# A change to a kernel

A Trainium2 kernel in raw Bass. Each change is traced through the code before it is run; then its result is given, and at the end why.

## The inputs

From the reference program:

~~~python
kernel_name = 'mk_gps_d2_gnn_r16_e6b60b'
~~~

The reference program's inputs, by name, type and shape:

~~~text
x: float32 [6250, 256]
src: int32 [100000]
dst: int32 [100000]
edge_attr_10: float32 [100000, 10]
edge_attr_4: float32 [100000, 4]
L0_gnn_W1: float32 [256, 1024]
L0_gnn_b1: float32 [1024]
L0_gnn_gamma: float32 [1024]
L0_gnn_beta: float32 [1024]
L0_gnn_W2: float32 [1024, 256]
L0_gnn_b2: float32 [256]
L0_mix_w_norm1: float32 [256]
L0_mix_w_qkv: float32 [256, 768]
L0_mix_w_out: float32 [256, 256]
L0_mix_b_out: float32 [256]
L0_mix_w_norm2: float32 [256]
L0_ffn_router_w1: float32 [256, 128]
L0_ffn_router_b1: float32 [128]
L0_ffn_router_w2: float32 [128, 6]
L0_ffn_router_b2: float32 [6]
L0_ffn_expert_w1: float32 [6, 256, 256]
L0_ffn_expert_b1: float32 [6, 256]
L0_ffn_expert_w2: float32 [6, 256, 256]
L0_ffn_expert_b2: float32 [6, 256]
L0_ffn_expert_w3: float32 [6, 256, 256]
L0_ffn_expert_b3: float32 [6, 256]
L1_gnn_w_00_0: float32 [64, 64]
L1_gnn_w_11_0: float32 [64, 64]
L1_gnn_w_01_1: float32 [64, 64]
L1_gnn_w_10_1: float32 [64, 64]
L1_gnn_fc_w1: float32 [10, 64]
L1_gnn_fc_w2: float32 [64, 1]
L1_mix_Wqkv: float32 [1536, 256]
L1_mix_Wout: float32 [256, 512]
L1_mix_bout: float32 [256]
L1_ffn_Wr: float32 [256, 8]
L1_ffn_br: float32 [8]
L1_ffn_W1: float32 [8, 256, 512]
L1_ffn_b1: float32 [8, 512]
L1_ffn_W2: float32 [8, 512, 256]
L1_ffn_b2: float32 [8, 256]
L1_ffn_gamma: float32 [256]
L1_ffn_beta: float32 [256]
~~~

## The kernel

This version passes the check below. Parts that the changes do not touch are left out, as marked.

~~~python
import math
from contextlib import ExitStack
import concourse.bass as bass
from concourse import mybir
F32 = mybir.dt.float32
I32 = mybir.dt.int32
U32 = mybir.dt.uint32
ALU = mybir.AluOpType
ACT = mybir.ActivationFunctionType
AX = mybir.AxisListType.X
ds = bass.ds
N, D, E = 6250, 256, 100000
P = 128
TN = 125
# ... lines 15 to 26 left out
HID = 1024
# ... lines 28 to 31 left out
NE1, F1 = 8, 512
# ... lines 33 to 53 left out
        self.sem, self.names, self.at = sem, names, 0
    def done(self, ins, name):
        assert self.names[self.at % len(self.names)] == name, (self.names, self.at, name)
        self.at += 1
        ins.then_inc(self.sem, 1)
    def wait(self, eng, i, name):
        value = i * len(self.names) + self.names.index(name) + 1
        if not isinstance(value, int) or value > 0:
            eng.wait_ge(self.sem, value)
# ... lines 63 to 70 left out
    def wait(self, eng, u, h):
        value = 16 * self.per * (h + 1)
        if not isinstance(value, int) or value > 0:
            eng.wait_ge(self.sems[u], value)
def pipeline(eng, n, stages, unroll=2, loop=True):
    deepest = max(lag for _, lag in stages)
    steps = n + deepest
    first = deepest + unroll
    def one(s, k=None):
# ... lines 80 to 86 left out
    if turns < 2 or not loop:
        first, turns = steps, 0
# ... lines 89 to 96 left out
def gps_kernel(nc, A, out):
    top = ExitStack()
    sem_names = iter(range(10000))
    def sem(name):
        return top.enter_context(nc.semaphore(f"{name}_{next(sem_names)}"))
# ... lines 102 to 113 left out
        def sb(self, name, shape, dt=F32):
            return self.ctx.enter_context(nc.sbuf_tensor(f"{self.name}_{name}", shape, dt))
        def sem(self, name):
            self.sems.append(nc.alloc_semaphore(name=f"{self.name}_{name}"))
            return self.sems[-1]
# ... lines 119 to 122 left out
    def sb(name, shape, dt=F32):
        return top.enter_context(nc.sbuf_tensor(name, shape, dt))
    def scratch(name, shape, dt=F32):
# ... lines 126 to 132 left out
    with top:
        ps = top.enter_context(nc.psum_tensor("ps", [P, 8, 512], F32))
# ... lines 135 to 153 left out
        gin_scale = layer0.enter_context(nc.sbuf_tensor("gin_scale", [P, HC], F32))
        gin_bias = layer0.enter_context(nc.sbuf_tensor("gin_bias", [P, HC], F32))
        hid = layer0.enter_context(nc.sbuf_tensor("gin_hid", [P, 2, HC, BN], F32))
# ... lines 157 to 160 left out
        NT, full = 2 * NB, 96
# ... lines 162 to 224 left out
        with Phase("p0") as ph:
# ... lines 226 to 254 left out
            with nc.Block() as block:
                @block.sync
                def _(e):
                    def load_x(b):
                        x_in.start_rows(e, xin[:, PIECES[b], :], spread(A["x"])[:, PIECES[b], :], b)
                    def store_xn(b):
                        e.wait_ge(s_normed, PIECES[b].stop)
                        for part in (slice(0, CUT), slice(CUT, TN)):
                            e.dma_start(spread(xn_d[0:N, :])[part, PIECES[b], :], xn[part, PIECES[b], :]).then_inc(xn_out, 16)
# ... lines 264 to 316 left out
                def _(e):
                    for b, at in enumerate(PIECES):
                        shifted.wait(e, b, "shift")
                        for k in range(at.start, at.stop):
                            e.activation(xn[:, k, :], xin[:, k, :], ACT.Identity,
                                         bias=shift[:, k:k + 1], scale=rs[:, 0, k:k + 1]).then_inc(s_normed, 1)
# ... lines 323 to 329 left out
                    def step(ins):
                        chained(e, ins, s_v, box)
# ... lines 332 to 390 left out
        with Phase("p3f") as ph:
# ... lines 392 to 402 left out
            with nc.Block() as block:
                @block.sync
                def _(e):
                    some = e.value_load(flag0[0:1, 0:1], min_val=0, max_val=E)
                    with e.If(some > 0):
                        e.wait_ge(s_lft, 3)
                        e.dma_start(left_d, lft[:, :]).then_inc(s_own, 16)
                        e.dma_start(rows[:, :, :], xn_d[0:N, :].rearrange("(t p) f -> p t f", p=TN)).then_inc(s_own, 16)
# ... lines 411 to 415 left out
                def _(e):
                    some = e.value_load(flag0[0:1, 0:1], min_val=0, max_val=E)
                    with e.If(some > 0):
                        with e.Fori(0, NTILE) as g:
                            e.tensor_copy(now[:, :], idx[:, ds(g, 1)]).then_inc(s_idx, 1)
# ... lines 421 to 435 left out
                            e.sem_inc(s_held["PE"], 1)
# ... lines 437 to 444 left out
                def _(e):
                    some = e.value_load(flag0[0:1, 0:1], min_val=0, max_val=E)
                    with e.If(some > 0):
# ... lines 448 to 453 left out
                        with e.Fori(0, NTILE) as g:
                            e.memset(start[:, :], -float(TN)).then_inc(s_chain, 1)
                            with e.Fori(0, NT) as w:
# ... lines 457 to 459 left out
                                e.tensor_scalar(off[:, :], lft[:, ds(g, 1)], start[:, 0:1], None,
                                                ALU.subtract).then_inc(s_chain, 1)
# ... lines 462 to 471 left out
        NCH, NV = -(-NTILE // P), P // UU
# ... lines 473 to 504 left out
        with Phase("g1") as ph:
            GB, HR, SR, LEAD, AR = 12, 7, 2, 10, 4
# ... lines 507 to 510 left out
            w1 = ph.sb("w1", [P, DC, HID])
# ... lines 512 to 568 left out
            s_w, s_w1, s_c, s_z, s_d, s_v, s_bn, s_ws, s_set, s_var, s_inv, s_parts, s_wz, s_wm = (
                ph.sem(n) for n in ("w", "w1", "c", "z", "d", "v", "bn", "ws", "set", "var", "inv", "parts", "wz", "wm"))
# ... lines 571 to 600 left out
            s_m, s_one, s_eps = ph.sem("m"), ph.sem("one"), ph.sem("eps")
# ... lines 602 to 620 left out
            silu = ph.steps("silu", "silu")
# ... lines 622 to 655 left out
            with nc.Block() as block:
                @block.sync
                def _(e):
# ... lines 659 to 699 left out
                    def load_rest(i):
# ... lines 701 to 711 left out
                        e.dma_start(w1[:, :, :], chunked(A["L0_gnn_W1"])).then_inc(s_w1, 16)
# ... lines 713 to 742 left out
                def _(e):
# ... lines 744 to 781 left out
                    def root(i):
# ... lines 783 to 786 left out
                        roots.done(e.activation(rr[:, i % AR:i % AR + 1], ss[:, i % AR:i % AR + 1], ACT.Sqrt,
                                                bias=eps[0:TN, 0:1], scale=1.0 / D), "root")
                    def one_plus(i):
                        inverse.wait(e, i, "inv")
                        fin.wait(e, i - 1, "gh")
                        gate.done(e.activation(gw[:, :], wn2[:, :], ACT.Identity, bias=ones[0:TN, 0:1],
                                               scale=rr[:, i % AR:i % AR + 1]), "g")
# ... lines 794 to 826 left out
                def _(e):
# ... lines 828 to 856 left out
                        def step(ins):
                            chained(e, ins, s_split, turns)
# ... lines 859 to 904 left out
                        joined.done(e.tensor_tensor(to, to, ps[:, 2, 0:DC * HEAVY].rearrange("p (c n) -> p c n", c=DC), ALU.add), "add")
# ... lines 906 to 1004 left out
                    def radial(i):
# ... lines 1006 to 1009 left out
                        silu.wait(e, i, "silu")
# ... lines 1011 to 1014 left out
                        rads.done(e.tensor_reduce(rad[:, i * UU:(i + 1) * UU], hwr[:, :, :], AX, ALU.add), "sum")
# ... lines 1016 to 1046 left out
                    def step(ins):
                        chained(e, ins, s_v, box)
# ... lines 1049 to 1057 left out
                    step(e.tensor_tensor(gin_bias[:, :], beta, hmv[:, :, 0], ALU.subtract))
                @block.tensor
                def _(e):
# ... lines 1061 to 1154 left out
                    def product(i):
                        zs.wait(e, i, "qz")
                        if i == ALONE:
                            silu.wait(e, NV - 1, "silu")
# ... lines 1159 to 1165 left out
                    def turn_weights(i):
# ... lines 1167 to 1170 left out
                        for k, m in enumerate(ORDER):
# ... lines 1172 to 1180 left out
                    def hidden_of(i):
# ... lines 1182 to 1185 left out
                        silu.wait(e, i - 1, "silu")
# ... lines 1187 to 1192 left out
                    def turn_h(i):
                        own_in.wait(e, i % SR, i // SR)
                        formed.wait(e, i - 1, "h")
                        if i == 0:
                            xcopy.wait(e, NB - 1, "T")
                            acts.wait(e, NB - 1, "rq")
                            e.wait_ge(s_w1, 16)
# ... lines 1200 to 1205 left out
                    def project_up(q):
                        def stage(i):
# ... lines 1208 to 1211 left out
                            for k in range(2):
                                f = (2 * q + k) * P
                                for c in range(DC):
                                    mm = e.matmul(ps[:, 5 + n % 2, k * BN:(k + 1) * BN], w1[:, c, f:f + P],
# ... lines 1216 to 1218 left out
                    timeline(LAST_STEP,
# ... lines 1220 to 1223 left out
                             (MIX, [(mix_out, 3), (mix_turn, 1)]), (NEAR, [(product, 13), (denominators, 8)]),
                             (FAR, [(far(product), 14), (far(denominators), 8)]),
                             *((UPQ[q], [(project_up(q), 0)]) for q in (3, 2, 1, 0)), (UPS, [(turn_h, 0)]),
# ... lines 1227 to 1244 stand in the diff
                self.st = ph.sb(f"{name}_st", [TN, bufs, tiles, 6])
                self.mv = ph.sb(f"{name}_mv", [TN, bufs, tiles, 2]) if mv is None else mv
                self.pre = ph.sb(f"{name}_pre", [TN, bufs, tiles])
# ... lines 1248 to 1268 left out
            def scaled(self, e, u, t, dst, src):
                return e.tensor_scalar(dst, src, self.mv[:, u, t, 0:1], self.rs[:, u, t:t + 1],
                                       ALU.subtract, ALU.mult)
# ... lines 1272 to 1291 left out
        gates = layer0.enter_context(nc.sbuf_tensor("gates", [TN, NT, 2], F32))
# ... lines 1293 to 1295 left out
        XB = 4
        xr = layer0.enter_context(nc.sbuf_tensor("job_in", [P, XB, 2, RW], F32))
        x_in = Landing([sem(f"job_in{u}") for u in range(XB)])
        def load_job(e, j):
            at = e.value_load(job_row[0:1, j:j + 1], min_val=0, max_val=NE0 * CAP + (NPADS - NE0 - 1) * JOB)
            return lambda: x_in.start(e.dma_start(xr[:, j % XB, :, :],
                                                  jobs_d[ds(at, JOB), :].rearrange("(t p) f -> p t f", t=2)), j % XB)
        with Phase("p5") as ph:
# ... lines 1304 to 1313 left out
            before = ph.sb("before", [TN, TN])
            token = ph.sb("token", [TN, NT])
            rank = ph.sb("rank", [TN, NE0])
            region = ph.sb("region", [P, NE0])
            upto = ph.sb("upto", [P, NE0, NE0])
            lg = ph.sb("lg", [TN, NT, NE0])
            prob = ph.sb("prob", [TN, NT, NE0])
            keys = ph.sb("keys", [TN, NT, NE0])
            big = ph.sb("big", [TN, NT])
            best = ph.sb("best", [TN, 2, NT])
            meta = ph.sb("meta", [TN, NT, 2])
            second = ph.sb("second", [TN, NT])
            picks = ph.sb("picks", [TN, 2, NT, NE0])
            chosen = ph.sb("chosen", [TN, 2, NT, NE0])
# ... lines 1328 to 1364 left out
            copied = ph.steps("copied", "cols")
# ... lines 1366 to 1379 left out
            for b, (lo, hi) in enumerate(BATCHES):
# ... lines 1381 to 1383 left out
            assert list(SEND.values()) == list(range(4 * NB))
# ... lines 1385 to 1389 left out
            def pad_rows(e, at, b):
                rows = jobs_d[ds(at, JOB), :].rearrange("(t p) f -> p t f", t=2)
                e.dma_start(rows[:, :, 0:D], blank[:, :, :]).then_inc(s_pad, 16)
                e.dma_start(rows[:, :, D:RW], pad[:, b, :, :]).then_inc(s_pad, 16)
            def pad_tails(e, experts):
                e.wait_ge(s_ending, 2)
                for x in experts:
                    at = e.value_load(tail[0:1, x:x + 1], min_val=0, max_val=NE0 * CAP - JOB)
                    e.dma_start(jobs_d[ds(at, JOB), :].rearrange("(p t) f -> p t f", t=2),
# ... lines 1399 to 1401 left out
            with nc.Block() as block:
                @block.sync
                def _(e):
# ... lines 1405 to 1411 left out
                    for i in range(NB):
# ... lines 1413 to 1420 left out
                        if i >= 2:
                            down.wait(e, i - 2, "rows")
                            h_in.start(e.dma_start(hid[:, slot(i), :, :].rearrange("p c n -> p (c n)"),
                                                   h1_d[ds(ORDER5[i], 1), :, :].rearrange("b p n -> (b p) n")), slot(i))
# ... lines 1425 to 1436 left out
                def _(e):
                    def bn_relu(half):
                        def stage(i):
                            if i >= 2:
                                h_in.wait(e, slot(i), (i - 2) // 2)
                            for c in range(HC // 2 * half, HC // 2 * (half + 1)):
                                relu.done(e.activation(hid[:, slot(i), c, :], hid[:, slot(i), c, :], ACT.Relu,
                                                       bias=gin_bias[:, c:c + 1], scale=gin_scale[:, c:c + 1]), str(c))
                        return stage
                    def copy(i):
                        turn.wait(e, i, "turn")
                        rhid.wait(e, i - 2, "rh")
                        copied.done(e.activation(f1T[:, i % 2, :, :],
                                                 ps[:, 2, 0:2 * BN].rearrange("p (c n) -> p c n", c=DC),
                                                 ACT.Copy), "cols")
                    def router_relu(i):
# ... lines 1453 to 1456 left out
                        ract.done(e.activation(rh[:, i % 2, :], ps[:, 3, 0:BN], ACT.Relu, bias=rb1[:, 0:1]), "relu")
# ... lines 1458 to 1466 left out
                    e.activation(ending.rearrange("p (a f) -> p a f", f=RW // 3),
                                 ones[:, 0:RW // 3].unsqueeze(1).broadcast_to([P, NE0 * 2 * 3, RW // 3]),
                                 ACT.Copy, scale=0.0).then_inc(s_ending, 1)
                    e.wait_ge(s_k, 3)
                    e.wait_ge(s_ending, 1)
                    e.activation(endings[:, :, :, D], pad[:, 0:NE0, :, 0], ACT.Copy).then_inc(s_ending, 1)
# ... lines 1473 to 1475 left out
                def _(e):
# ... lines 1477 to 1489 left out
                    def turned(i):
                        ln.norm.wait(e, i, "f1")
                        copied.wait(e, i - 1, "cols")
# ... lines 1493 to 1498 left out
                    def router(i):
                        if i == 0:
                            e.wait_ge(s_w, 80)
                        copied.wait(e, i, "cols")
# ... lines 1503 to 1560 left out
                def _(e):
                    box = [0]
                    def step(ins):
                        chained(e, ins, s_v, box)
# ... lines 1565 to 1611 left out
                    def pick(k, at, n, to):
                        ranks = rank[:, :].unsqueeze(1).broadcast_to([TN, n, NE0])
# ... lines 1614 to 1697 left out
        with Phase("p6") as ph:
            WB, YB, ZB, AB = 3, 4, 4, 4
            wj = ph.sb("wj", [P, WB, WW])
            flat = hid[:, :, :, :].rearrange("p u c n -> p (u c n)")
# ... lines 1702 to 1715 left out
            copied = ph.steps("copied", "x")
            up = [ph.steps(n, "mm") for n in ("a", "b", "c")]
# ... lines 1718 to 1720 left out
            first = ph.steps("first", "g1", "a")
# ... lines 1722 to 1733 left out
            with nc.Block() as block:
# ... lines 1735 to 1754 left out
                def _(e):
# ... lines 1756 to 1769 left out
                    def normed(m):
# ... lines 1771 to 1773 left out
                        for t in range(2):
                            for name, to, x in (("s", xm[:, r, t, 0:MUL], acc[:, r, t, 0:MUL]),
                                                ("v", xm[:, r, t, MUL:D].rearrange("p (m i) -> p i m", m=3),
                                                 acc[:, r, t, MUL:D].rearrange("p (i m) -> p i m", m=3))):
                                ln.norm.done(e.activation(to, x, ACT.Identity, bias=shift[:, r, t:t + 1],
                                                          scale=ln.rs[:, i, t:t + 1]), f"{name}{t}")
                    def gate_first(m):
                        z_in.wait(e, m % ZB, m // ZB)
                        gated.done(e.activation(acc[:, m % AB, 0, :], z[:, m % ZB, 0, 0, :], ACT.Copy,
                                                scale=gates[:, 2 * ORDER5[m], 0:1]), "g0")
# ... lines 1784 to 1789 left out
                def _(e):
                    def turn_x(j, u, h):
                        x_in.wait(e, j % XB, j // XB)
                        copied.wait(e, j - 1, "x")
# ... lines 1794 to 1798 left out
                    def layer(k, src):
                        def stage(j, u, h):
                            if k == 0:
                                weights.wait(e, j, "w")
                                copied.wait(e, j, "x")
                            else:
                                act[k - 1].wait(e, j, "c1")
                            act[k].wait(e, j - 2, "c1")
# ... lines 1807 to 1813 left out
                    def layer_c(j, u, h):
                        act[1].wait(e, j, "c1")
# ... lines 1816 to 1824 left out
                def _(e):
# ... lines 1826 to 1833 left out
                    def first_gate(m):
# ... lines 1835 to 1839 left out
                        first.wait(e, m, "g1")
# ... lines 1841 to 1845 left out
                def _(e):
# ... lines 1847 to 1865 left out
                    def mix(m):
                        r = m % AB
                        for t in range(2):
                            first.wait(e, m, "a")
# ... lines 1870 to 1892 left out
        def edge_sums(e, bank, rows, hotw, w=WIN, at=0):
# ... lines 1894 to 1903 left out
        def sums_of(bank, w=WIN, at=0):
            at = at + (copies(4 * w) - 1) * 4 * w
            return ps[:, bank, at:at + SL * w].rearrange("p (k n) -> p k n", k=SL)
        with Phase("p8f") as ph:
# ... lines 1908 to 1931 left out
            s_pad, s_eT, s_ec, s_hid, s_silu, s_w, s_wz = (ph.sem(n) for n in ("pad", "eT", "ec", "hid", "silu", "w", "wz"))
            with nc.Block() as block:
                @block.sync
                def _(e):
                    some = e.value_load(flag0[0:1, 0:1], min_val=0, max_val=E)
                    with e.If(some > 0):
# ... lines 1938 to 1945 left out
                        with e.Fori(0, NT) as i:
                            e.dma_start(x2, tile_of(xm_d[0:N, :], i)).then_inc(s_x2, 16)
                            e.wait_ge(s_y, 1)
                            e.sem_clear(s_y)
                            e.dma_start(tile_of(xm_d[N:2 * N, :], i), x2).then_inc(s_st, 16)
# ... lines 1951 to 1953 left out
                def _(e):
                    some = e.value_load(flag0[0:1, 0:1], min_val=0, max_val=E)
                    with e.If(some > 0):
                        e.memset(w1b[:, :, :], 0.0).then_inc(s_wz, 1)
                        e.wait_ge(s_pad, 32)
                        with e.Fori(0, NG) as g:
                            e.tensor_copy(now[:, :], idx[:, ds(g * 2, 2)]).then_inc(s_idx, 1)
                            e.wait_ge(s_idx, 1)
                            for j in range(2):
                                e.indirect_dma_start(got[:, j, :], None, xm_d[0:N, :], bass.IndirectOffsetOnAxis(
                                    ap=now[:, j:j + 1], axis=0)).then_inc(s_rows, 16)
                            e.dma_start(emb[:, :, :], emb_d[ds(g * (2 * P), 2 * P), :].rearrange("(j p) f -> p j f", p=P))\
# ... lines 1966 to 1974 left out
                def _(e):
                    some = e.value_load(flag0[0:1, 0:1], min_val=0, max_val=E)
                    with e.If(some > 0):
                        with e.Fori(0, NG) as g:
                            e.wait_ge(s_eT, 1)
                            e.activation(embT[:, :], ps[0:2 * K1, 2, 0:P], ACT.Copy).then_inc(s_ec, 1)
                            e.wait_ge(s_hid, 1)
                            e.activation(hs, ps[:, 3, 0:2 * C1].rearrange("p (j c) -> p j c", j=2), ACT.Silu,
                                         scale=K1 ** -0.5).then_inc(s_silu, 1)
# ... lines 1984 to 1986 left out
                def _(e):
                    some = e.value_load(flag0[0:1, 0:1], min_val=0, max_val=E)
# ... lines 1989 to 1992 left out
                            e.sem_inc(s_held["PE"], 1)
# ... lines 1994 to 2011 left out
                def _(e):
                    some = e.value_load(flag0[0:1, 0:1], min_val=0, max_val=E)
                    wt = wts[:, 0:NTILE, :].rearrange("p (g j) k -> p g j k", j=2)
                    with e.If(some > 0):
                        e.memset(msg[:, :, :], 0.0).then_inc(s_l, 1)
                        e.wait_ge(s_l, 16 * 4 + 1)
                        with e.Fori(0, NG) as g:
# ... lines 2019 to 2021 left out
                            e.tensor_reduce(rad[:, :], hwr, AX, ALU.add).then_inc(s_w, 1)
# ... lines 2023 to 2025 left out
                            e.tensor_tensor(wr[:, :, :], wt[:, ds(g, 1), :, :].rearrange("p g j k -> p (g j) k"),
# ... lines 2027 to 2029 left out
                            with e.Fori(0, NW) as w:
# ... lines 2031 to 2033 left out
                                e.tensor_scalar(off[:, :], left[:, ds(g, 1), :].rearrange("p g j -> p (g j)"),
                                                start[:, 0:1], None, ALU.subtract).then_inc(s_chain, 1)
# ... lines 2036 to 2041 left out
                                to = msg[:, :, ds(w * WIN, WIN)]
# ... lines 2043 to 2047 left out
                        with e.Fori(0, NT) as i:
                            e.tensor_copy(mt[:, :, :], msg[:, :, ds(i * TN, TN)]).then_inc(s_mt, 1)
                            e.wait_ge(s_x2, i * 16 + 16)
                            e.wait_ge(s_mm, i + 1)
                            e.tensor_copy(off[0:TN, 0:1], xm_root[:, ds(i, 1)]).then_inc(s_half, 1)
# ... lines 2053 to 2057 left out
        rwt = sb("rwt", [P, DC, NE1])
        br = sb("br", [1, NE1])
        s_head = sem("head")
        with Phase("g2") as ph:
            GB, HR, LEAD, FIRST = 13, 7, 5, 0
            XI, XB, XR, FR = 5, 4, 8, 4
# ... lines 2064 to 2100 left out
            f3 = ph.sb("f3", [TN, FR, D])
            f3T = ph.sb("f3T", [P, FR, DC, TN])
# ... lines 2103 to 2111 left out
            silu = ph.steps("silu", "silu")
# ... lines 2113 to 2124 left out
            sizes = ph.steps("sizes", "sum", "mean", "prod")
# ... lines 2126 to 2132 left out
            f_out, t_out = (Landing([sem(f"{n}{u}") for u in range(FR)]) for n in ("fo", "to"))
# ... lines 2134 to 2139 left out
            copied = ph.steps("copied", "c0", "c1")
            GROUPS = every(FIRST, 1, NG)
            UNITS = [(n, v) for n in range(1, NCH) for v in range(NV)]
            RAD = [FIRST + 4 + P // 2 * (n - 1) + 13 * v // 4 for n, v in UNITS]
            CHUNKS = [RAD[NV * n + NV - 1] for n in range(NCH - 1)]
# ... lines 2145 to 2151 left out
            ZERO = [b if b < RB else P9[b - RB] + 5 for b in range(NT)]
            for b in range(RB, NT):
                assert ZERO[b] < FIRST + OPENS[b - 1] // 2 + LEAD + 2, b
            assert sorted(ZERO) == ZERO
# ... lines 2156 to 2161 stand in the diff
            assert WINS[ALONE - 1] <= 36
            ADDS = [GROUPS[g] + LEAD + (2 if g >= ALONE else 3 - g % 2) for g in range(NG)]
            def last_of(g):
                return g if g >= ALONE else g | 1
            def bank_of(g):
                return (FREE[g % 4], 0) if g >= ALONE else (g // 2 % 2, g % 2 * D)
            BEFORE = [max((last_of(k) for k in range(g) if bank_of(k)[0] == bank_of(g)[0] and last_of(k) < g), default=-1)
# ... lines 2169 to 2171 left out
            with nc.Block() as block:
                @block.sync
                def _(e):
# ... lines 2175 to 2192 left out
                    off = e.value_load(own_row[0:1, 0:1], min_val=0, max_val=N)
                    def load_rest(i):
                        e.dma_start(wq[:, :, :], chunked(A["L1_mix_Wq"])).then_inc(s_c, 16)
                        e.dma_start(wo[:, :, :], chunked(A["L1_mix_WoutT"])).then_inc(s_c, 16)
                        e.dma_start(f3[:, 0, :], A["L1_mix_bout"].partition_broadcast(TN)).then_inc(s_c, 16)
                        e.dma_start(rwt[:, :, :], chunked(A["L1_ffn_Wr"])).then_inc(s_head, 16)
                        e.dma_start(br[:, :], A["L1_ffn_br"].rearrange("(a n) -> a n", a=1)).then_inc(s_head, 16)
                    def load(i):
# ... lines 2201 to 2209 left out
                        x_in.start(e.dma_start(x2[:, i % XI, :], xm_d[ds(off + i * TN, TN), :]), i % XI)
# ... lines 2211 to 2213 left out
                    def store_f3(i):
                        ln.norm.wait(e, i, "f")
                        f_out.start(e.dma_start(tile_of(f3_d, i), f3[:, i % FR, :]), i % FR)
                    def store_f3T(i):
                        copied.wait(e, i, "c1")
                        t_out.start(e.dma_start(f3T_d[i], f3T[:, i % FR, :, :].rearrange("p c n -> p (c n)")), i % FR)
                    timeline(LAST_STEP, (CHUNKS[:-1], [(lambda i: load_emb(i + 2), 2)]), (KV, [(store_kT, 4), (load_kv, 0)]), ([FIRST], [(load_rest, 0)]),
                             (P9, [(load, 0), (store_x3, 6)]), (F3, [(store_f3, 1), (store_f3T, 6)]))
                @block.gpsimd
                def _(e):
                    def gather(g):
                        summed.wait(e, g - GB, "sums")
                        e.sem_inc(s_held["Pool"], 1)
                        for j in range(2):
                            landed.start(e.indirect_dma_start(
                                got[:, 2 * (g % GB) + j, :], None, xm_d[0:N, :],
# ... lines 2230 to 2232 left out
                def _(e):
                    def zero(b):
# ... lines 2235 to 2237 left out
                        for part in (*pads, to):
                            ins = e.activation(part, iota[:, 0:1].unsqueeze(2).broadcast_to([P, SL, part.shape[2]]), ACT.Copy)
                        blank.done(ins, "zero")
                    def square(i):
                        sizes.wait(e, i - 1, "sum")
                        dots.wait(e, i - 2, "dots")
                        for q, bank, to, name, copy in ((0, KB, k1, "k", "raw"), (H1, V, v1, "v", "copy")):
# ... lines 2245 to 2247 left out
                            squares.done(e.activation(to[:, i % 2, :], ps[0:TN, bank, :], ACT.Copy), copy)
# ... lines 2249 to 2252 left out
                    def deviations(i):
                        ln.stats.wait(e, 2 * i + 1, "pre")
                        ln.norm.wait(e, 2 * i + 1 - XR, "f")
                        at = slice(2 * i % XR, 2 * i % XR + 2)
                        spread_of.done(e.activation(ln.rs[:, at, 0], ln.pre[:, at, 0], ACT.Sqrt), "dev")
                    def copy(i):
# ... lines 2259 to 2265 stand in the diff
                        ready.wait(e, g, "hot")
                        scaled.wait(e, n - 1, "wr")
                        summed.wait(e, g - HR, "sums")
                        w = WINS[g]
                        for m in range(4):
                            ins = e.activation(hotw[:, u, 1, m * w:(m + 1) * w], hot[:, u, 1, 0:w], ACT.Copy,
                                               scale=chunk(n)[:, k, m:m + 1])
                        ready1.done(ins, "hotw")
                    def copy_emb(i):
                        eturn.wait(e, i, "turn")
                        hidden.wait(e, i - 2, "hid")
                        ecopy.done(e.activation(embT[:, i % 2, :], ps[0:UU * K1, 2, 0:P], ACT.Copy), "embT")
                    def do_silu(i):
                        hidden.wait(e, i, "hid")
                        rads.wait(e, i - 2, "mul")
                        silu.done(e.activation(hs[:, i % 2, :, :],
                                               ps[:, 7, 0:UU * C1].rearrange("p (u c) -> p u c", u=UU),
                                               ACT.Silu, scale=K1 ** -0.5), "silu")
                    timeline(LAST_STEP, (GROUPS, [(weigh, 3)]), (RAD, [(do_silu, 7), (copy_emb, 3)]), (ZERO, [(zero, 0)]),
                             (KV, [(square, 7), (roots, 10)]), (PAIRS, [(deviations, 9)]), (F3, [(copy, 4)]))
                @block.vector
                def _(e):
                    e.memset(w1b[:, :, :], 0.0).then_inc(s_wz, 1)
                    def mask(i):
                        e.memset(same[:, :], 0.0).then_inc(s_z, 1)
                        e.wait_ge(s_z, 1)
                        for q in range(2):
                            qs = slice(q * HD1, (q + 1) * HD1)
                            e.memset(same[qs, qs], 1.0 / N).then_inc(s_z, 1)
                    def centre(i):
                        e.wait_ge(s_w, 16)
                        heads = wkv[:, :, :].rearrange("p c (h d) -> p (c h) d", d=HD1)
                        e.tensor_reduce(means[:, :], heads, AX, ALU.add).then_inc(s_p, 1)
# ... lines 2299 to 2312 left out
                    def radial(i):
# ... lines 2314 to 2317 left out
                        silu.wait(e, i, "silu")
# ... lines 2319 to 2322 left out
                        n, v = UNITS[i]
                        if v == 0:
                            rturn.wait(e, n - 2, "T")
                        rads.done(e.tensor_reduce(rad[:, v * UU:(v + 1) * UU], hwr[:, :, :], AX, ALU.add), "sum")
# ... lines 2327 to 2333 left out
                    places = [e.alloc_register(f"g2_place{k}") for k in range(4)]
                    def accumulate(g):
                        if g % 4 == 0:
                            k = min(4, NG - g)
                            e.reg_load(places[0:k], base[0:1, g:g + k])
                        at = e.snap(places[g % 4], min_val=0, max_val=RING1 - 1)
# ... lines 2340 to 2345 left out
                        to = ring[:, :, ds(at, w)]
                        added.done(e.tensor_tensor(to, to, sums_of(bank_of(g)[0], w, bank_of(g)[1]), ALU.add), "add")
# ... lines 2348 to 2357 left out
                    def size(i):
# ... lines 2359 to 2361 left out
                        sizes.done(e.tensor_reduce(ms[:, u, :], sq[:, :, :], AX, ALU.add), "sum")
                        sizes.wait(e, i, "sum")
                        sizes.done(e.tensor_scalar(ms[:, u, :], ms[:, u, :], 1.0 / HD1, 1e-5, ALU.mult, ALU.add), "mean")
                        sizes.wait(e, i, "mean")
# ... lines 2366 to 2390 left out
                    def add_bias(i):
                        if i == 0:
                            e.wait_ge(s_c, 48)
                            e.tensor_copy(bout[:, 0:MUL], f3[:, 0, 0:MUL]).then_inc(s_b, 1)
                            e.tensor_copy(by_part(bout[:, MUL:D]), by_vector(f3[:, 0, MUL:D])).then_inc(s_b, 1)
# ... lines 2396 to 2412 left out
                    def f3_of(i):
                        if i % 2 == 0:
                            at = slice(i % XR, i % XR + 2)
# ... lines 2416 to 2418 left out
                        turn.wait(e, i - FR, "turn")
                        f_out.wait(e, i % FR, i // FR - 1)
                        ln.norm.done(ln.scaled(e, i % XR, 0, f3[:, i % FR, :], x3[:, i % XR, :]), "f")
                    timeline(LAST_STEP, (ADDS[0::2], [(lambda i: accumulate(2 * i), 0)]), (ADDS[1::2], [(lambda i: accumulate(2 * i + 1), 0)]), ([P9[b] for b in FOLD], [(fold, 3)]),
                             (RAD, [(radial, 9)]), (CHUNKS, [(scale_weights, 12)]), (GROUPS, [(make_hot, 1)]), ([FIRST], [(centre, 1)]), ([FIRST + 8], [(mask, 0)]),
                             (KV, [(scale_k, 11), (size, 8), (copy_k, 3)]),
                             (MIX, [(mix_masked, 0), (mix_inner, 2), (mix_outer, 4)]),
                             (F3, [(f3_of, 0)]), (P9, [(x3_of, 5), (add_bias, 3)]))
                @block.tensor
                def _(e):
# ... lines 2429 to 2435 left out
                    def turn_emb(i):
                        n, v = UNITS[i]
# ... lines 2438 to 2446 left out
                    def hidden_of(i):
# ... lines 2448 to 2450 left out
                        silu.wait(e, i - 1, "silu")
# ... lines 2452 to 2469 left out
                    def products(i):
                        kn.wait(e, i, "k")
                        squares.wait(e, i, "copy")
                        for j in range(IC):
                            js = slice(j * P, (j + 1) * P)
# ... lines 2475 to 2491 left out
                    def product(i):
# ... lines 2493 to 2501 left out
                            folded.wait(e, FOLD.index(i), "pad")
                        for k in range(SL):
                            mm = e.matmul(to[:, FILLED[k]], ring[:, k, cols(i)], wm[:, k, FILLED[k]], start=False, stop=(k == SL - 1))
# ... lines 2505 to 2513 stand in the diff
                             (KV, [(products, 13), (project, 5), (turn_k, 2)]), (MIX, [(mix_wo, 1), (mix_wq, 3)]), (F3, [(turned, 3)]),
                             (P9, [(product, 4)]))
        with Phase("p11") as ph:
            FC = F1 // P
            w1 = ph.sb("w1", [P, 2, DC, F1])
            w2 = ph.sb("w2", [P, 2, FC, D])
            b1 = ph.sb("b1", [P, 2, FC])
            bias = ph.sb("bias", [TN, D])
            gamma = ph.sb("gamma", [TN, D])
            beta = ph.sb("beta", [TN, D])
            gates = ph.sb("gates", [P, 2])
            b2 = ph.sb("b2", [1, 2, D])
# ... lines 2526 to 2538 stand in the diff
            gate = flat[0:1, at + 3 * NE1 + 6:at + 3 * NE1 + 8]
            chosen = ph.sb("chosen", [1, 2], I32)
            f3T = ph.sb("f3T", [P, 2, 2, DC * TN])
            hid = ph.sb("hid", [P, 2, 2, FC, BN])
            f3 = ph.sb("f3", [TN, 2, 2, D])
# ... lines 2544 to 2551 left out
            sums = ph.steps("sums", "bias", "z")
            ln = RowNorm(ph, "ln", ("n0", "n1"))
            fin = ph.steps("fin", "beta", "gamma", "out")
            with nc.Block() as block:
                @block.sync
                def _(e):
                    for landing, n in ((x_out, XR), (f_out, FR), (t_out, FR)):
                        for u in range(n):
                            landing.wait(e, u, (NT - 1 - u) // n)
                    def load_columns(i, u, h):
                        up.wait(e, i - 2, BANKS[-1])
                        c_in.start(e.dma_start(f3T[:, u, :, :], f3T_d[ds(i * 2, 2), :, :].rearrange("t p n -> p t n")), u)
                    def load_rows(i, u, h):
                        sums.wait(e, i - 2, "bias")
                        f_in.start(e.dma_start(f3[:, u, :, :], rows_of(f3_d, i)), u)
                        fin.wait(e, i - 2, "beta")
                        x_in.start(e.dma_start(x3[:, u, :, :], rows_of(x3_d, i)), u)
                    def store(i, u, h):
                        fin.wait(e, i, "out")
                        y_out.start(e.dma_start(rows_of(out, i), y[:, u, :, :]), u)
# ... lines 2572 to 2581 stand in the diff
                    load_columns(1, 1, 0)
                    for k in range(2):
                        e.dma_start(w2[:, k, :, :], A["L1_ffn_W2"][ds(x[k], 1), :, :]
                                    .rearrange("e (c p) n -> p (e c) n", p=P)).then_inc(s_w2, 16)
                        e.dma_start(b2[:, k, :], A["L1_ffn_b2"][ds(x[k], 1), :]).then_inc(s_w2, 16)
# ... lines 2587 to 2589 left out
                    def later(load):
                        return lambda i, u, h: None if isinstance(i, int) and i < 2 else load(i, u, h)
# ... lines 2592 to 2595 left out
                def _(e):
                    e.wait_ge(s_head, 2 * 16)
                    e.wait_ge(s_pe, 1)
                    for c in range(DC):
                        mm = e.matmul(ps[0:1, 6, 0:NE1], mean[:, c:c + 1], rwt[:, c, :],
# ... lines 2601 to 2603 left out
                    e.matmul(ps[:, 7, 0:2], ones[0:1, :], gate[:, :], start=True, stop=True).then_inc(s_pe, 1)
                    def layer_up(i, u, h):
                        c_in.wait(e, u, h)
                        for q in range(FC):
# ... lines 2608 to 2615 stand in the diff
                                                  start=(c == 0), stop=(c == DC - 1))
                            up.done(mm, BANKS[q])
                    def layer_down(i, u, h):
                        if isinstance(i, int) and i == 0:
# ... lines 2620 to 2631 left out
                                              w2[:, k, f, :], start=(j == 0), stop=(j == 2 * FC - 1))
                        down.done(mm, "rows")
                    pipeline(e, NB, [(layer_down, 1), (layer_up, 0)])
                @block.scalar
# ... lines 2636 to 2642 stand in the diff
                        if isinstance(i, int) and i == 0:
                            e.wait_ge(s_b1, 2 * 16)
                        down.wait(e, i - 2, "rows")
                        for q in range(FC):
                            up.wait(e, i, BANKS[q])
                            for m in range(2):
                                k, f = divmod(2 * q + m, FC)
                                ins = e.activation(hid[:, u, k, f, :], ps[:, q, m * BN:(m + 1) * BN], ACT.Gelu,
                                                   bias=b1[:, k, f:f + 1])
# ... lines 2652 to 2656 left out
                @block.vector
                def _(e):
                    box = [0]
# ... lines 2660 to 2687 stand in the diff
                    e.sem_inc(s_e, 1)
                    e.wait_ge(s_e, 6)
                    step(e.tensor_scalar(one[:, :], gate[:, 1:2], 1.0, None, ALU.add))
                    step(e.reciprocal(gate[:, 0:1], one[:, :]))
# ... lines 2692 to 2703 left out
                    step(e.tensor_copy(bias[:, :], ps[0:TN, 6, 0:D]))
# ... lines 2705 to 2707 left out
                    def residual(i, u, h):
# ... lines 2709 to 2713 left out
                        sums.done(e.tensor_tensor(z[:, u, :, :], f3[:, u, :, :], both(bias), ALU.add), "bias")
                        down.wait(e, i, "rows")
                        sums.wait(e, i, "bias")
# ... lines 2717 to 2730 left out
def lay_out(inputs):
# ... lines 2732 to 2734 left out
    inner = wqkv.shape[0] // 3
# ... lines 2736 to 2739 left out
def kernel(**inputs):
# ... lines 2741 to 2745 left out
    for name, a in lay_out(inputs).items():
        a = _np.ascontiguousarray(a)
        arrays[f"in_{name}"] = a
        args[name] = nc.dram_tensor(f"in_{name}", a.shape, mybir.dt.from_np(a.dtype), kind="ExternalInput").ap()
    out = nc.dram_tensor("out_0", (N, D), F32, kind="ExternalOutput").ap()
# ... lines 2751 to 2753 left out
~~~

## The check

Each version is built for the chip and then run in the instruction-level simulator with its race detector on. The run must end, and the outputs must be finite and agree with the reference within bounds. A version can fail by a data race, a semaphore race, a deadlock, NaN or inf, wrong values, a read of memory that it has not written, or a refusal by the build. The simulator fills memory that was never written with NaN and refuses most reads of bytes that still belong to an earlier tile.

## Change 1, to the kernel above

~~~diff
--- before.py
+++ after.py
@@ -1227,18 +1227,6 @@
                              (WTS, [(turn_weights, 2)]), (EDGE, [(hidden_of, 5), (turn_emb, 1)]),
                              ([EDGE[-1]], [(turn_radial, 11)]))
         tables.close()
-        def pick_two(e, step, prob, rank, best, first, keys, picks):
-            shape = list(prob.shape)
-            ranks = rank.unsqueeze(1).broadcast_to(shape)
-            for k in range(2):
-                step(e.tensor_reduce(best[:, k, :], prob, AX, ALU.max))
-                step(e.tensor_tensor(keys, prob, best[:, k, :].unsqueeze(2).broadcast_to(shape), ALU.is_equal))
-                step(e.tensor_tensor(keys, keys, ranks, ALU.mult))
-                step(e.tensor_reduce(first[:, k, :], keys, AX, ALU.max))
-                step(e.tensor_tensor(picks[:, k, :, :], ranks, first[:, k, :].unsqueeze(2).broadcast_to(shape),
-                                     ALU.is_equal))
-                if k == 0:
-                    step(e.scalar_tensor_tensor(prob, picks[:, k, :, :], -2.0, prob, ALU.mult, ALU.add))
         class RowNorm:
             def __init__(self, ph, name, writes, tiles=2, bufs=2, mv=None, rs=None):
                 self.tiles, self.bufs = tiles, bufs
@@ -2156,6 +2144,11 @@
             PAIRS = [P9[b] for b in range(1, NT, 2)]
             F3 = [P9[b | 1] + 12 + 3 * (b % 2) for b in range(NT)]
             LAST_STEP = P9[-1] + 26
+            SPARE = next(i for i in range(NT) if F3[i] + 3 > RAD[-1] + 24)
+            def turn_bank(i):
+                return 7 if i >= SPARE and (i - SPARE) % 2 == 0 else TURN
+            def turned_last(i):
+                return max((k for k in range(i) if turn_bank(k) == turn_bank(i)), default=-1)
             XT, KB, V, DOTS = 4, 3, 5, 6
             ROWS, TURN, FREE = 3, 5, (0, 1, 4, 6)
             ALONE = -(-(MIX[0] + 10 - FIRST) // 4) * 4
@@ -2259,7 +2252,7 @@
                         turn.wait(e, i, "turn")
                         t_out.wait(e, i % FR, i // FR - 1)
                         for c in range(DC):
-                            copied.done(e.activation(f3T[:, i % FR, c, :], ps[:, TURN, c * TN:(c + 1) * TN], ACT.Copy,
+                            copied.done(e.activation(f3T[:, i % FR, c, :], ps[:, turn_bank(i), c * TN:(c + 1) * TN], ACT.Copy,
                                                      accum_out=fsum[:, c, i:i + 1]), f"c{c}")
                     def weigh(g):
                         u, n, k = g % HR, g // (P // 2), 2 * g % P + 1
@@ -2505,9 +2498,11 @@
                         rows.done(mm, "rows")
                     def turned(i):
                         ln.norm.wait(e, i, "f")
-                        copied.wait(e, i - 1, "c1")
+                        copied.wait(e, turned_last(i), "c1")
+                        if i == SPARE:
+                            silu.wait(e, len(UNITS) - 1, "silu")
                         for c in range(DC):
-                            mm = e.transpose(ps[:, TURN, c * TN:(c + 1) * TN], f3[:, i % FR, c * P:(c + 1) * P],
+                            mm = e.transpose(ps[:, turn_bank(i), c * TN:(c + 1) * TN], f3[:, i % FR, c * P:(c + 1) * P],
                                              ident[0:TN, 0:TN])
                         turn.done(mm, "turn")
                     timeline(LAST_STEP, (GROUPS, [(sums, LEAD)]), (RAD, [(hidden_of, 5), (turn_emb, 1)]), (CHUNKS, [(turn_radial, 11)]),
@@ -2526,13 +2521,13 @@
             CAPACITY = -(-N * 5 // (4 * NE1))
             s_in, s_b1, s_w2, s_sc, s_v, s_e, s_pe, s_sel = (
                 ph.sem(n) for n in ("in", "b1", "w2", "sc", "v", "e", "pe", "sel"))
-            s_w1 = [ph.sem(f"w1_{k}") for k in range(2)]
+            s_w1 = [ph.sem(f"w1_{k}") for k in range(3)]
+            W1_PARTS = [(0, slice(0, F1 // 2)), (0, slice(F1 // 2, F1)), (1, slice(0, F1))]
             flat = wts[:, :, :].rearrange("p r k -> p (r k)")
             mean = flat[:, 0:DC]
             lg, ex, rw, rank = (flat[0:1, DC + k * NE1:DC + (k + 1) * NE1] for k in range(4))
             at = DC + 4 * NE1
-            keys = flat[0:1, at:at + NE1].rearrange("p (a n) -> p a n", a=1)
-            picks = flat[0:1, at + NE1:at + 3 * NE1].rearrange("p (k a n) -> p k a n", k=2, a=1)
+            keys, rest = (flat[0:1, at + k * NE1:at + (k + 1) * NE1] for k in range(2))
             best = flat[0:1, at + 3 * NE1:at + 3 * NE1 + 2].rearrange("p (k a) -> p k a", k=2)
             first = flat[0:1, at + 3 * NE1 + 2:at + 3 * NE1 + 4].rearrange("p (k a) -> p k a", k=2)
             one = flat[0:1, at + 3 * NE1 + 4:at + 3 * NE1 + 5]
@@ -2572,10 +2567,12 @@
                     load_columns(0, 0, 0)
                     load_rows(0, 0, 0)
                     e.wait_ge(s_sel, 1)
-                    x = [e.value_load(chosen[0:1, k:k + 1], min_val=0, max_val=NE1 - 1) for k in range(2)]
-                    for k in range(2):
-                        e.dma_start(w1[:, k, :, :], A["L1_ffn_W1"][ds(x[k], 1), :, :]
-                                    .rearrange("e (c p) n -> p (e c) n", p=P)).then_inc(s_w1[k], 16)
+                    picked = [e.alloc_register(f"p11_expert{k}") for k in range(2)]
+                    e.reg_load(picked, chosen[0:1, 0:2])
+                    x = [e.snap(r, min_val=0, max_val=NE1 - 1) for r in picked]
+                    for done, (k, at) in zip(s_w1, W1_PARTS):
+                        e.dma_start(w1[:, k, :, at], A["L1_ffn_W1"][ds(x[k], 1), :, at]
+                                    .rearrange("e (c p) n -> p (e c) n", p=P)).then_inc(done, 16)
                     for k in range(2):
                         e.dma_start(b1[:, k, :], A["L1_ffn_b1"][ds(x[k], 1), :].rearrange("e (c p) -> p (e c)", p=P),
                                     allow_slow_non_contiguous=True).then_inc(s_b1, 16)
@@ -2608,8 +2605,9 @@
                             act.wait(e, i - 1, BANKS[q])
                             for m in range(2):
                                 k, f = divmod(2 * q + m, FC)
-                                if isinstance(i, int) and i == 0 and f == 0:
-                                    e.wait_ge(s_w1[k], 16)
+                                for done, (x, at) in zip(s_w1, W1_PARTS):
+                                    if isinstance(i, int) and i == 0 and (k, f * P) == (x, at.start):
+                                        e.wait_ge(done, 16)
                                 for c in range(DC):
                                     mm = e.matmul(ps[:, q, m * BN:(m + 1) * BN], w1[:, k, c, f * P:(f + 1) * P],
                                                   f3T[:, u, :, c * TN:(c + 1) * TN],
@@ -2636,7 +2634,7 @@
                 def _(e):
                     for k in range(2):
                         e.wait_ge(s_e, 2 * k + 1)
-                        e.activation(ex[:, :], lg[:, :], ACT.Exp).then_inc(s_e, 1)
+                        e.activation(ex[:, :], lg[:, :], ACT.Exp, scale=-1.0, bias=one[:, 0:1]).then_inc(s_e, 1)
                     e.wait_ge(s_e, 5)
                     e.activation(gate[:, 1:2], one[:, :], ACT.Exp).then_inc(s_e, 1)
                     def gelu(i, u, h):
@@ -2660,28 +2658,30 @@
                     def step(ins):
                         chained(e, ins, s_v, box)
                     def softmax(k):
-                        step(e.tensor_reduce(one[:, :], lg[:, :], AX, ALU.max))
-                        step(e.tensor_scalar(lg[:, :], lg[:, :], one[:, 0:1], None, ALU.subtract))
+                        step(e.tensor_reduce(one[:, :], lg[:, :], AX, ALU.min))
                         e.sem_inc(s_e, 1)
                         e.wait_ge(s_e, 2 * k + 2)
                         step(e.tensor_reduce(one[:, :], ex[:, :], AX, ALU.add))
                         step(e.reciprocal(one[:, :], one[:, :]))
                         step(e.tensor_scalar(rw[:, :], ex[:, :], one[:, 0:1], None, ALU.mult))
                     step(e.tensor_reduce(mean[:, :], fsum[:, :, :], AX, ALU.add))
-                    step(e.tensor_scalar(mean[:, :], mean[:, :], 1.0 / N, None, ALU.mult))
                     e.sem_inc(s_pe, 1)
                     step(e.tensor_scalar(rank[:, :], iota[0:1, 0:NE1], -1.0, 8.0, ALU.mult, ALU.add))
                     e.wait_ge(s_head, 2 * 16)
                     e.wait_ge(s_pe, 2)
-                    step(e.tensor_tensor(lg[:, :], ps[0:1, 6, 0:NE1], br[:, :], ALU.add))
+                    step(e.scalar_tensor_tensor(lg[:, :], ps[0:1, 6, 0:NE1], -1.0 / N, br[:, :], ALU.mult, ALU.subtract))
                     softmax(0)
                     step(e.tensor_scalar(lg[:, :], rw[:, :], float(N), None, ALU.mult))
                     step(e.reciprocal(lg[:, :], lg[:, :]))
                     step(e.tensor_scalar(lg[:, :], lg[:, :], float(CAPACITY), 1.0, ALU.mult, ALU.min))
-                    step(e.tensor_tensor(lg[:, :], lg[:, :], rw[:, :], ALU.mult))
+                    step(e.scalar_tensor_tensor(lg[:, :], lg[:, :], -1.0, rw[:, :], ALU.mult, ALU.mult))
                     softmax(1)
-                    pick_two(e, step, rw[:, :].unsqueeze(1), rank[:, :], best[:, :, :], first[:, :, :],
-                             keys[:, :, :], picks[:, :, :, :])
+                    for k, x in enumerate((rw, rest)):
+                        step(e.tensor_reduce(best[:, k, :], x[:, :], AX, ALU.max))
+                        step(e.scalar_tensor_tensor(keys[:, :], x[:, :], best[:, k, 0:1], rank[:, :], ALU.is_equal, ALU.mult))
+                        step(e.tensor_reduce(first[:, k, :], keys[:, :], AX, ALU.max))
+                        if k == 0:
+                            step(e.scalar_tensor_tensor(rest[:, :], rank[:, :], first[:, 0, 0:1], rw[:, :], ALU.not_equal, ALU.mult))
                     step(e.tensor_scalar(chosen[:, :], first[:, :, 0], -1.0, 8.0, ALU.mult, ALU.add))
                     e.sem_inc(s_sel, 1)
                     step(e.tensor_tensor(one[:, :], best[:, 1, :], best[:, 0, :], ALU.subtract))
~~~

### Trace

1. Hunks in order:
   - `pick_two` is deleted.
   - g2 gains `SPARE`, `turn_bank` (bank 7 or `TURN`=5) and `turned_last`.
   - `copy` reads `turn_bank(i)`.
   - `turned` writes that bank, waits on `turned_last(i)`, and at SPARE also waits on `silu`.
   - p11: `s_w1` becomes three semaphores with `W1_PARTS`. `keys` becomes 2-D, and `rest` replaces `picks`.
   - sync: `reg_load` plus `snap`, and three w1 loads.
   - `layer_up` waits per part.
   - scalar: `Exp` takes scale -1 and bias `one`.
   - vector: negated logits, no 1/N on `mean`, and an inline top-two.

2. Bank choice. For i < SPARE the bank is 5. Then SPARE uses 7, SPARE+1 uses 5, SPARE+2 uses 7. `turned_last(0)` is -1, and `copied.wait(e, -1, "c1")` computes -1*2+1+1 = 0, which emits no wait, as `i - 1` did at i=0. At SPARE the value is -1 again, because no earlier k used bank 7. SPARE+1 waits on copy SPARE-1, the last reader of bank 5. SPARE+2 waits on copy SPARE. The writer therefore always follows the last transposed-tile reader of its own bank.

3. Who else holds bank 7 in g2? The printed reader is `do_silu`, with `ps[:, 7, 0:UU * C1]`, fed by `hidden_of` on PE. Step SPARE adds `silu.wait(e, len(UNITS) - 1, "silu")`, which is the last activation reading it. The hidden matmuls are earlier on the same PE queue, and the Trainium skill page on TensorE says matmuls start and complete in program order. The other named banks are XT=4, KB=3, V=5, DOTS=6, ROWS=3, FREE=(0,1,4,6), and `copy_emb` reads 2. The bank of `turn_radial` is left out. It last runs at RAD[-1]+11 with its reader at +12, well before +24.

4. Can the silu wait deadlock? `turned(SPARE)` sits at F3[SPARE]+3 > RAD[-1]+24. The last `hidden_of` is at RAD[-1]+5, `do_silu` at +7 and `radial` at +9, each earlier in its own engine's timeline. Nothing they wait for is printed as coming after the SPARE transpose. No cycle.

5. Does `next(...)` find a value? E=100000 gives at least 782 tiles, so NCH is about 7 and RAD[-1] = 4 + 64*5 + 13*(NV-1)//4. With NV=16 that is 372, and the threshold is 396. The groups number about 391 plus LEAD, and F3 adds 12 or more to P9, so the last tiles sit past 400. The exact P9 and UU are left out, but the order of size fits.

6. Was anything resting on the removed `copied.wait(i-1)`? f3 slots are guarded by `turn.wait(e, i - FR, "turn")`, f3T slots by `t_out.wait`, and `copy` waits `turn` i. Bank 5's earlier user V ends before the P9 steps and was not covered by that wait at i=0 either. With bank 7 written while ACT reads bank 5, the banks differ, so there is no collision. Columns c*TN reach 250 fp32, inside one bank.

7. w1 parts: F1=512, FC=4. The parts are (0,0:256), (0,256:512) and (1,0:512). In `layer_up` q=0 gives (0,0),(0,1); q=1 gives (0,2),(0,3); q=2 gives (1,0). Matches come at (0,0), (0,256) and (1,0), each waiting for 16 on its own semaphore before the first matmul that reads the part. f=1, f=3 and the rest of k=1 follow on the queue. `x` and `at` are local to `layer_up`. Each semaphore carries one DMA, so no partial counts mix. In the source, `(e c)` still merges with e of size 1, and slicing n leaves the c stride alone.

8. Does rebinding `at` spoil a slice? `W1_PARTS` is evaluated before `at = DC + 4 * NE1`. The sync loop's `at` is local to that block function, and `gate`, `best` and `first` are built outside it. They are unaffected.

9. Register load: `e.reg_load(picked, chosen[0:1, 0:2])` follows `wait_ge(s_sel, 1)`, and `chosen` is I32 [1,2]. The list form is already used as `e.reg_load(places[0:k], base[...])`, and `snap` is taken after the load. The registers are not rewritten.

10. Softmax numbers. The PE now multiplies the raw sum, and `scalar_tensor_tensor(lg, ps, -1.0 / N, br, mult, subtract)` gives -(mean·W) - br = -logit. One PSUM input and one SBUF input are legal. `one` = min(lg) = -max logit. Exp(-lg + one) = exp(logit - max). Second round: lg = -(min(1, cap/(rw·N))·rw), negated likewise. Both softmaxes match the old ones up to rounding.

11. Hand-off of `one`: the vector step writes it, then `sem_inc(s_e,1)` raises s_e to 1 (3 on the second pass). Scalar waits for 2k+1, reads, and increments to 2k+2. Vector waits for that before `tensor_reduce(one...)`. The read-then-overwrite is closed by the activation's completion increment. The body of `chained` is left out; the old `lg` hand-off depended on the same step. Later increments to 5 and 6 are unchanged.

12. Top two: keys = (x == best)*rank, first = max of keys, rank = 8..1 unique. rest = (rank != first)*rw is written at k=0 before k=1 reads it. The winner becomes 0 and the others stay positive, so best[1] is the true second, as with the -2 offset. `rest` occupies at+8..at+16 and `best` starts at at+24, so there is no overlap. `best[:, k, 0:1]` is [1,1] fp32, and all operands start at partition 0, one quadrant. The operand order matches the deleted call.

13. Other uses of removed names: `picks` in p5 is its own tile, and p5 prints its own `pick`. No printed line calls `pick_two`. `mean` unscaled has one printed reader, the router matmul, and 1/N is restored after it.

14. Weighing: the riskiest new access is the PE write of bank 7 at SPARE, closed by `silu.wait(e, len(UNITS) - 1, "silu")`, with reuse closed by `turned_last`. The sign algebra balances in both softmaxes. What remains is hidden use of bank 7 and a near-tie in expert choice, neither shown. The forecast is a pass.

Verdict before the run: it passes the check (chance of passing: 88 in 100).

### Result

The version passed the check. It also gave the right result on a Trainium2 chip.

## Why change 1 passed

A near version failed with a data race:

~~~text
PsumBankConflict: PSUM bank conflict (core 0): PE WRITE(ps) and the earlier Activation READ(ps) both use PSUM bank 5, partitions 0-31, and nothing orders them: the earlier instruction is Activation instruction #2720 and engine PE is only synchronized with Activation instructions through #2718.
Prior Instruction I-34806 : ACT Activation out=[dt.float32@g2_f3T_set+125:[[1000, 128], [1, 125]], dt.float32@fsum_set+50:[[100, 128], [1, 1]]] in=[dt.float32@ps_set+2685:[[4096, 128], [1, 125]], 0, 1, 0] func=ActivationFunctionType.Copy  update:S[g2_copied]++1
[cut]
~~~

From that version to this one:

~~~diff
--- before.py
+++ after.py
@@ -2145,4 +2145,9 @@
             F3 = [P9[b | 1] + 12 + 3 * (b % 2) for b in range(NT)]
             LAST_STEP = P9[-1] + 26
+            SPARE = next(i for i in range(NT) if F3[i] + 3 > RAD[-1] + 24)
+            def turn_bank(i):
+                return 7 if i >= SPARE and (i - SPARE) % 2 == 0 else TURN
+            def turned_last(i):
+                return max((k for k in range(i) if turn_bank(k) == turn_bank(i)), default=-1)
             XT, KB, V, DOTS = 4, 3, 5, 6
             ROWS, TURN, FREE = 3, 5, (0, 1, 4, 6)
@@ -2248,5 +2253,5 @@
                         t_out.wait(e, i % FR, i // FR - 1)
                         for c in range(DC):
-                            copied.done(e.activation(f3T[:, i % FR, c, :], ps[:, TURN, i % 2 * D + c * TN:i % 2 * D + (c + 1) * TN], ACT.Copy,
+                            copied.done(e.activation(f3T[:, i % FR, c, :], ps[:, turn_bank(i), c * TN:(c + 1) * TN], ACT.Copy,
                                                      accum_out=fsum[:, c, i:i + 1]), f"c{c}")
                     def weigh(g):
@@ -2494,8 +2499,9 @@
                     def turned(i):
                         ln.norm.wait(e, i, "f")
-                        copied.wait(e, i - 2, "c1")
+                        copied.wait(e, turned_last(i), "c1")
+                        if i == SPARE:
+                            silu.wait(e, len(UNITS) - 1, "silu")
                         for c in range(DC):
-                            at = i % 2 * D + c * TN
-                            mm = e.transpose(ps[:, TURN, at:at + TN], f3[:, i % FR, c * P:(c + 1) * P],
+                            mm = e.transpose(ps[:, turn_bank(i), c * TN:(c + 1) * TN], f3[:, i % FR, c * P:(c + 1) * P],
                                              ident[0:TN, 0:TN])
                         turn.done(mm, "turn")
~~~

The change lets PE transpose tile i while ACT still copies tile i-1. That is safe only if the two tiles use different PSUM banks. `turn_bank` gives bank 5 before SPARE and alternates 7 and 5 from there. `copied.wait(e, turned_last(i), "c1")` holds each write until the last copy out of the same bank is done. Before SPARE this is still i-1.

The near version kept both tiles in bank 5 at columns `i % 2 * D` and waited only on i-2. Its message names ACT reading `ps_set+2685`. That is 5*512+125: bank 5, chunk 1, with `fsum_set+50`, so tile 0. PE is synchronized only through #2718, not #2720. The PE writer is cut from the message. It is likely the transpose of tile 1, whose wait on -1 has value 0 and emits nothing. Disjoint columns do not help: the PSUM page makes bank × quadrant the unit of collision, reads against writes included, and the message says the same.

Bank 7 brings a second neighbour, `do_silu` reading `ps[:, 7, 0:UU * C1]`. `silu.wait(e, len(UNITS) - 1, "silu")` at SPARE orders the first transpose there after the last of those reads. Dropping that wait alone is not run.

The trace in hindsight. The forecast was right. Steps 2 and 3 decided it: each bank's previous reader is waited for, and the last silu read is waited for at SPARE. 

Step 5 took NV=16, since UU and P9 are left out. The build going through settles that `next(...)` finds a tile. Step 6 guessed that the users of V=5 end before the P9 steps, and step 3 left the bank of `turn_radial` open. The detector's silence settles both for this schedule. Step 11 rests on the left-out body of `chained`, and the pass settles that too. Step 14's near-tie in expert choice is settled for the checked inputs only.

To carry over. When a PSUM buffer is double-buffered to relax a wait, check that the two copies lie in different banks, not merely in different columns of one. For each borrowed bank, find the wait on its previous user's last read.
